# A change to a kernel

A Trainium2 kernel in raw Bass. Each change is traced through the code before it is run; then its result is given, and at the end why.

## The inputs

From the reference program:

~~~python
kernel_name = 'mk_seq_postln_d1_jaxref_r4_80f470'
~~~

The reference program's inputs, by name, type and shape:

~~~text
L0_attn_x: float32 [1, 4096, 256]
L0_attn_Wq: float32 [256, 256]
L0_attn_Aq: float32 [256, 8]
L0_attn_Bq: float32 [8, 256]
L0_attn_Wk: float32 [256, 256]
L0_attn_Ak: float32 [256, 8]
L0_attn_Bk: float32 [8, 256]
L0_attn_Wv: float32 [256, 256]
L0_attn_Av: float32 [256, 8]
L0_attn_Bv: float32 [8, 256]
L0_attn_Wp: float32 [256, 256]
L0_ffn_Wg: float32 [256, 8]
L0_ffn_W1: float32 [8, 256, 1024]
L0_ffn_b1: float32 [8, 1024]
L0_ffn_W2: float32 [8, 1024, 256]
L0_ffn_b2: float32 [8, 256]
~~~

## The kernel

This version passes the check below. Parts that the changes do not touch are left out, as marked.

~~~python
import math
from collections import deque, namedtuple
from contextlib import ExitStack
import numpy as np
import concourse.bass as bass
from concourse import mybir
F32 = mybir.dt.float32
F16 = mybir.dt.float16
BF16 = mybir.dt.bfloat16
I32 = mybir.dt.int32
U32 = mybir.dt.uint32
ACT = mybir.ActivationFunctionType
ALU = mybir.AluOpType
AX = mybir.AxisListType
P = 128
T = 4096
D = 256
H = 16
DH = D // H
G = 4
NG = H // G
QB = 512
NB = T // QB
KT = QB // P
# ... lines 25 to 36 left out
SCALE = 256.0
# ... lines 38 to 42 left out
F_BIAS = 16 * len(FPARTS)
FROWS = F_BIAS + 3
HALF = 64
NP_ = H // 2
VW = DH + 1
E = 8
# ... lines 49 to 66 left out
FIRST_PAIR = [next(i for i in range(NP_) if PAIR_TILES[i] > KT * b) for b in range(NB)]
assert sorted(TILES) == TILES
COLS = 4
# ... lines 70 to 74 left out
def columns():
    cols = [[] for _ in range(COLS)]
# ... lines 77 to 96 left out
def plan():
    cols = columns()
    steps, jobs, p, masks, exps, copied = [], [], 0, 0, 0, 0
    stores = [0] * ACCS
    for t in range(max(map(len, cols))):
        step, ended = [], []
# ... lines 103 to 132 left out
LAG = 2
RING = 4
SLOTS_S = 3
ACCS = 4
STEPS, JOBS = plan()
UNITS = [u for s in STEPS for u in s if u]
N_STEPS = len(STEPS)
# ... lines 140 to 142 left out
    for _t, _s in enumerate(STEPS):
        if _s[_c % 2] and _c // 2 in _s[_c % 2].tiles and _s[_c % 2].tiles[_c // 2].first:
            FREED[_t, _c] = max([j.copied for j in JOBS if j.end < _t and any(c == _c for c, _, _ in j.heads)], default=0)
N_TURNS = N_STEPS + LAG
STORE_AT = {t: [j for j in JOBS if j.end + LAG == t] for t in range(N_TURNS)}
BLOCK_END = {b: max(j.end + LAG for j in JOBS if any(of == b for _, of, _ in j.heads)) for b in range(NB)}
TILE_ORDER = (2, 3, 0, 1)
WEIGHT_ORDER = (1, 0, 2)
BLOCK_TURNS = {b: [t for t in range(N_STEPS) for u in STEPS[t] if u and any(a.b == b for a in u.tiles.values())] for b in range(NB)}
FIRST_TURN = {b: min(BLOCK_TURNS[b]) for b in range(NB)}
LAST_TURN = {b: max(BLOCK_TURNS[b]) for b in range(NB)}
# ... lines 154 to 180 stand in the diff
        if _p[2:] == (0, 0):
            for _k in range(4):
                SPLIT_X_AT[_t - 5 + _k] = (_p[1], _k)
        if _p[2:] == (1, 1):
            KEYS_AT[_t + 3] = _p[1]
        if _p[2:] == (3, 1):
            QUERIES_AT[max(_t + 3, LAST_TURN[_p[1] - 2] + 1)] = _p[1]
            assert _t + 8 <= FIRST_TURN[_p[1]]
    if _p[0] == "value" and _p[2] == KT - 1 and _p[1] + 2 < NB:
        X_AT[_t + 1] = _p[1] + 2
assert len(KEYS_AT) == len(QUERIES_AT) == NB - 2 and len(SPLIT_X_AT) == 4 * (NB - 2) and min(SPLIT_X_AT) >= 0
# ... lines 192 to 224 stand in the diff
assert all(z - a >= 2 for a, z in zip(PIECES, PIECES[1:]))
BEFORE = {z: PIECE_AT[a] for a, z in zip(PIECES, PIECES[1:])}
CLEAR_X_AT = {8 + 11 * (4 * k + i): (k, a, z) for k in range(4) for i, (a, z) in enumerate(((0, 4), (4, 8), (8, 12), (12, ROWS_X)))}
assert max(CLEAR_X_AT) < min(SCATTER_AT) - 5
def alone(eng):
    eng.sem_inc(PASSED["sem"], 1)
PASSED = {}
class Chain:
    def __init__(self, eng, sem, base, steps):
        self.eng, self.sem, self.base, self.steps, self.n = eng, sem, base, steps, 0
    def did(self, ins):
        self.n += 1
        ins.then_inc(self.sem, 1)
    def wait(self):
        self.eng.wait_ge(self.sem, self.base + self.n)
    def end(self):
# ... lines 241 to 243 left out
def build(nc, io):
    with ExitStack() as ctx:
        def sb(name, shape, dt, c=ctx):
            return c.enter_context(nc.sbuf_tensor(name, shape, dt))
        def psum(name, shape, dt, c):
            return c.enter_context(nc.psum_tensor(name, shape, dt))
        def sem(name):
            return ctx.enter_context(nc.semaphore(name))
        def dram(name, shape, dt):
            return nc.dram_tensor(name, shape, dt, kind="Internal").ap()
        attnT = dram("attnT", (2 * D, T), F32)
        sums = dram("sums", (2 * H, T), F32)
# ... lines 256 to 258 left out
        flag = sb("flag", [1, 1], I32)
        x1_all = sb("x1_all", [P, NB, KT, D], F32)
        dest_all = sb("dest_all", [P, NB, KT * 2], U32)
        PASSED["sem"] = sem("passed")
        with ExitStack() as mid:
            r = Router(io, lambda n, sh, dt: sb(n, sh, dt, mid), sem, attnT, sums, inverse, slots_x, result, x1_all, dest_all)
            out_stored = [sem(f"out_stored{k}") for k in range(ACCS)]
# ... lines 266 to 272 stand in the diff
    def __init__(s, words):
        s.words, s.used = words, 0
# ... lines 275 to 283 left out
class Operands:
    def __init__(o, sb, sem):
        pairs = [NP_ - FIRST_PAIR[b] for b in range(NB)]
        o.mem = sb("kop", [P, sum(pairs) * QB], F16)
        o.k = [o.mem[0:HALF + FROWS, sum(pairs[:b]) * QB:sum(pairs[:b + 1]) * QB].rearrange("p (i t) -> p i t", t=QB)
               for b in range(NB)]
        o.q = sb("qop", [HALF + FROWS, 2, NP_, QB], F16)
        o.v = sb("v_aug", [P, T // P, H, VW], F32)
        o.k_loaded = [sem(f"k_loaded{u}") for u in range(2)]
        o.q_rows = sem("q_rows")
        o.q_loaded = [sem(f"q_loaded{u}") for u in range(2)]
    def key(o, e, h, kt):
# ... lines 296 to 302 left out
        for s, (_, pk) in enumerate(FPARTS):
# ... lines 304 to 307 left out
    def load_bias(o, eng, bias, b):
        src = bias[b].rearrange("(i e) a t -> e a i t", e=2)
        for e in range(2):
            eng.dma_start(o.k[b][HALF * e + F_BIAS:HALF * e + FROWS], src[e][:, FIRST_PAIR[b]:]).then_inc(o.k_loaded[b % 2], 16)
    def load_queries(o, eng, fparts, b):
        for s, (pq, _) in enumerate(FPARTS):
# ... lines 314 to 317 left out
class Project:
# ... lines 319 to 323 left out
    def __init__(j, io, sb, sem, dram, flag, o, r, spare, first):
        j.io, j.flag, j.o, j.r = io, flag, o, r
# ... lines 326 to 330 left out
        j.sq = sb("sq", [P, 4, QB], BF16)
# ... lines 332 to 342 left out
        j.less = sb("less", [P, 2, 1], F32)
        j.hsel = sb("hsel", [P, 32], BF16)
# ... lines 345 to 352 stand in the diff
        j.w_loaded = sem("w_loaded")
        j.hsel_set = sem("hsel_set")
# ... lines 355 to 368 left out
        j.stored = [sem(f"stored{m}") for m in range(4)]
# ... lines 370 to 374 left out
        j.bnd_step = sem("bnd_step")
# ... lines 376 to 403 left out
        for a, z, to in j.ROWS[m % 2]:
# ... lines 405 to 409 left out
        for h, to in (SWAPPED, SWAPPED[::-1]):
# ... lines 411 to 433 left out
    def pe_half(j, pe, n, k, h, out):
        m, cols = TILE_ORDER[k], slice(h * (QB // 2), (h + 1) * (QB // 2))
# ... lines 436 to 491 left out
        c.did(dve.scalar_tensor_tensor(out=f[:, 1], in0=j.bias_in[:, 0], scalar=-OFFSET, in1=f[:, 0], op0=ALU.add, op1=ALU.add))
# ... lines 493 to 495 left out
        c.did(dve.scalar_tensor_tensor(out=f[:, 0], in0=h[:, 0], scalar=-1.0 / BIAS_UP[0], in1=f[:, 1], op0=ALU.mult, op1=ALU.add))
# ... lines 497 to 499 left out
        c.did(dve.scalar_tensor_tensor(out=f[:, 1], in0=h[:, 1], scalar=-1.0 / BIAS_UP[1], in1=f[:, 0], op0=ALU.mult, op1=ALU.add))
# ... lines 501 to 503 left out
    def dve_weights(j, dve, banks):
        dve.wait_ge(j.w_scaled, 2)
        for i, m in enumerate(WEIGHT_ORDER):
            dve.wait_ge(j.lora_mm, i + 1)
            scale = (0.25 * SCALE, SCALE, 1.0)[m]
# ... lines 509 to 544 left out
    def dve_half(j, dve, n, k, h, bank):
        m, cols = TILE_ORDER[k], slice(h * (QB // 2), (h + 1) * (QB // 2))
        head = j.part[:, m, 0, cols]
        dve.wait_ge(j.proj_mm, j.done(n, k, h))
        dve.wait_ge(j.stored[m], j.stores(m, n))
# ... lines 550 to 557 left out
    def dve_parts(j, dve, m, head, low, sq, bank):
# ... lines 559 to 563 left out
        dve.tensor_tensor(sq, head, head, ALU.mult).then_inc(j.sq_done, 1)
    def dve_norm(j, dve, n, bank):
        dve.wait_ge(j.norm_mm, n + 1)
        dve.tensor_reduce(j.nmax[:, n:n + 1], bank, AX.X, ALU.max).then_inc(j.norm_max, 1)
    def dve_value(j, dve, n, s, bank):
        dve.wait_ge(j.v_mm, n * KT + s + 1)
        dve.tensor_copy(j.o.v[:, n * KT + s, :, 0:DH], bank[:, 0:D].rearrange("p (h d) -> p h d", h=H)).then_inc(j.v_out, 1)
        dve.tensor_copy(j.r.xg[:, n * KT + s], bank[:, D:D + E]).then_inc(j.v_out, 1)
    def dve_peak(j, dve):
        dve.wait_ge(j.norm_max, NB)
        dve.wait_ge(j.peaks, 2 * (NB - 1))
        dve.tensor_reduce(j.nm[:], j.nmax[:], AX.X, ALU.max).then_inc(j.bnd_step, 1)
        for k in range(2):
            dve.tensor_reduce(j.pm[:, k:k + 1], j.peak[:, k], AX.X, (ALU.max, ALU.min)[k]).then_inc(j.bnd_step, 1)
        dve.wait_ge(j.bnd_step, 3)
        dve.scalar_tensor_tensor(out=j.pm[:, 0:1], in0=j.pm[:, 1:2], scalar=-1.0, in1=j.pm[:, 0:1], op0=ALU.mult,
                                 op1=ALU.max).then_inc(j.bnd_step, 1)
# ... lines 581 to 587 stand in the diff
        dve.tensor_tensor(bnd[:, 0:2], heads[:, 0:2], heads[:, 2:4], ALU.mult).then_inc(j.bnd_step, 1)
# ... lines 589 to 595 stand in the diff
        dve.tensor_scalar(j.flag[:], j.one[:, 1:2], -1.0, 1.0, ALU.mult, ALU.add).then_inc(j.bnd_step, 1)
    def flag_of(j, eng):
        eng.wait_ge(j.bnd_step, 11)
        return eng.value_load(j.flag[0:1, 0:1], min_val=0, max_val=1)
class General:
    UNITS = 2 * KT
    def __init__(y, nc, io, sem, dram, attnT, sums, j, o, prob, ps_s, ps_o, r):
        WIDE = T + QB - P
        y.nc, y.io, y.attnT, y.sums, y.j, y.o = nc, io, attnT, sums, j, o
# ... lines 605 to 617 left out
        y.acc = mem.take([P, QB], F32)
# ... lines 619 to 622 left out
        y.rows = mem.take([3 * KT * G, P], BF16)
# ... lines 624 to 630 left out
        y.scattered = sem("g_scattered")
# ... lines 632 to 636 left out
        y.stored = sem("g_stored")
# ... lines 638 to 679 left out
        for s, (_, pk) in enumerate(PAIRS):
# ... lines 681 to 685 left out
        for s, (pq, _) in enumerate(PAIRS):
# ... lines 687 to 736 left out
    def tensor(y, pe, flag):
        OFF = T - P
        with pe.If(flag):
# ... lines 740 to 750 left out
            with pe.Fori(0, NG) as g:
                pe.wait_ge(y.m_kload, g * (16 * LOADS) + 16 * LOADS)
                alone(pe)
                with pe.Fori(0, NB) as b:
                    pe.wait_ge(y.m_qload, (g * NB + b) * (16 * (LOADS - 1)) + 16 * (LOADS - 1))
                    alone(pe)
                    with pe.Fori(0, b + 1) as j:
                        here = y.nc.s_assert_within(OFF + j * QB - b * QB, P * (KT - 1), OFF, skip_runtime_bounds_check_because="j is at most b")
                        for n in range(y.UNITS):
                            qt, half = n // 2, n % 2
# ... lines 761 to 815 left out
    def vector(y, dve, flag):
        with dve.If(flag):
            y.enter(dve)
            dve.memset(y.ps_o[:], 0.0).then_inc(y.a_step, 1)
            for n in range(4 * NB):
                scale = 1.0 / SCALE
# ... lines 822 to 832 left out
            with dve.Fori(0, NG) as g:
                with dve.Fori(0, NB) as b:
# ... lines 835 to 837 left out
                    with dve.Fori(0, b + 1) as j:
                        n0 = (y.chunks(g, b) + j) * y.UNITS
                        dve.wait_ge(y.m_run, (y.chunks(g, b) + j) + B + 1)
                        for n in range(y.UNITS):
                            qt, half = n // 2, n % 2
# ... lines 843 to 887 left out
    def scalar(y, act, flag):
        with act.If(flag):
            y.enter(act)
            with act.Fori(0, NG) as g:
                with act.Fori(0, NB) as b:
                    B = g * NB + b
                    act.wait_ge(y.m_T, B + 2)
                    act.wait_ge(y.m_out, B * 192 + 192)
                    act.activation(y.rows[:], y.ps_t, ACT.Identity).then_inc(y.m_rows, 1)
                    act.wait_ge(y.m_rows, B + 2)
                    dst = y.shift.rearrange("(g h) a t -> g a h t", h=G)
                    for a in range(3):
                        for qt in range(KT):
                            r0 = a * KT * G + qt * G
                            act.dma_start(dst[g, a, :, bass.ds(b * QB + qt * P, P)],
                                          y.rows[r0:r0 + G, :]).then_inc(y.m_out, 16)
            def tile(t, r, diag):
                q0 = r * P if diag else 0
                act.wait_ge(y.a_scores, t + (r + 1))
                act.wait_ge(y.a_pv, t + (r + 1))
                alone(act)
                act.activation(y.prob[:, :, q0:], y.ps_m[:, :, q0:], ACT.Exp).then_inc(y.a_exp, 1)
            with act.Fori(0, NG) as g:
                for b in range(NB):
                    t0 = tiles_before(g, b)
                    if b >= 1:
                        with act.Fori(0, b) as j:
                            for r in range(KT):
                                tile(t0 + j * KT, r, False)
                    for r in range(KT):
                        tile(t0 + KT * b, r, True)
            act.wait_ge(y.m_out, 192 * (NG * NB + 1))
            y.attended(act)
            for n in range(NB - 1):
                y.r.act_gate(act, n)
            y.leave(act)
# ... lines 924 to 939 left out
def attend(nc, io, sb, psum, sem, dram, attnT, sums, flag, slots_x, r, out_stored):
    with ExitStack() as st:
        o = Operands(lambda n, sh, dt: sb(n, sh, dt, st), sem)
        prob = sb("prob", [P, RING, 2, 2, QB], F32, st)
        acc = sb("acc", [P, ACCS, QB], F32, st)
# ... lines 945 to 953 left out
        evicted = sem("evicted")
# ... lines 955 to 957 left out
        j = Project(io, lambda n, sh, dt: sb(n, sh, dt, st), sem, dram, flag, o, r,
                    Space(r.x1[:, 2:].rearrange("p n t d -> p (n t d)")), Space(words))
        last = Space(o.mem[:, (o.mem.shape[1] - QB * (NP_ - FIRST_PAIR[NB - 1])):].bitcast(F32))
        r.wpn, r.ones_f = last.take([P, 2, D], F32), last.take([P, P], F32)
        y = General(nc, io, sem, dram, attnT, sums, j, o, words, ps_s, ps_r, r)
# ... lines 963 to 965 left out
        with nc.Block() as block:
            @block.sync
            def _(sp):
# ... lines 969 to 981 left out
                r.load_constants(sp)
                for t in range(N_TURNS):
# ... lines 984 to 991 stand in the diff
                    if piece[0] == "half" and piece[3] == 1:
                        j.store(sp, piece[1], piece[2])
# ... lines 994 to 1003 left out
                    if t == FLAG_TURN:
                        f = j.flag_of(sp)
                        y.sync(sp, f, masked, mask_count)
                        r.load_last_x(sp)
# ... lines 1008 to 1014 stand in the diff
                        b = LOAD_AT[t]
                        for k in range(ACCS):
                            done = [job.stores for job in JOBS if job.number % ACCS == k and any(of == b for _, of, _ in job.heads)]
                            if done:
                                sp.wait_ge(out_stored[k], max(done))
# ... lines 1020 to 1023 left out
            def _(pe):
# ... lines 1025 to 1088 left out
                def piece(kind, n=0, k=0, h=0):
# ... lines 1090 to 1122 left out
            def _(act):
# ... lines 1124 to 1130 left out
                for k in range(4):
                    j.act_head(act, 1, k, banks(k))
                for s in range(KT):
# ... lines 1134 to 1140 stand in the diff
                        act.wait_ge(pv_done, t - RING + 1)
                    for n, u in enumerate(STEPS[t]):
                        if u:
                            act.wait_ge(scores, u.p + 1)
                            for e, z in runs(u.tiles):
# ... lines 1146 to 1151 stand in the diff
                pool.wait_ge(j.q_row_set, 3)
                for u in range(2):
                    for e in range(2):
                        for a in range(3):
                            row = HALF * e + F_BIAS + a
                            pool.dma_start(o.q[row:row + 1, u], j.q_row[:, a:a + 1].broadcast_to([1, NP_, QB])).then_inc(o.q_rows, 16)
# ... lines 1158 to 1162 left out
                for t in range(N_STEPS):
# ... lines 1164 to 1173 left out
                    if t in CLEAR_X_AT:
                        k, a, z = CLEAR_X_AT[t]
                        pool.dma_start(slots[k, :, a:z], empty[:].unsqueeze(1).broadcast_to([P, z - a, ROW])).then_inc(x_cleared, 16)
# ... lines 1177 to 1184 left out
            def _(dve):
# ... lines 1186 to 1197 left out
                def evict(job):
                    dve.wait_ge(pv_done, job.end + 1)
                    a = job.number % ACCS
                    held = job.stores - 32 * len(job.heads)
                    if held:
                        dve.wait_ge(out_stored[a], held)
                    for first, past in job.copies:
                        rows = slice(32 * first, 32 * past)
                        dve.tensor_copy(acc[rows, a], ps_o[rows]).then_inc(evicted, 1)
                choice = None
                for t in range(N_TURNS):
# ... lines 1209 to 1228 left out
                    for job in STORE_AT[t]:
                        evict(job)
                    if t in SPLIT_X_AT:
                        j.dve_split_x(dve, *SPLIT_X_AT[t])
                    if t == SETUP_TURN - 2:
                        r.dve_constants(dve)
                    if t in INVERT_AT:
# ... lines 1236 to 1241 stand in the diff
                        next(choice)
RSQRT_MAGIC = 0x5F3759DF
NEWTON = 3
RSQRT_STEPS = 3 + 3 * NEWTON
def rsqrt_guess(c, var, tmp):
    dve = c.eng
    v, _, _, a, b = tmp
# ... lines 1249 to 1254 left out
def newton(c, k, tmp, out):
    dve = c.eng
    v, sq, half, a, b = tmp
    root = (b, a)[k % 2]
    to = out if k == NEWTON - 1 else (a, b)[k % 2]
    c.did(dve.tensor_tensor(sq, root, root, ALU.mult))
    c.wait()
    c.did(dve.scalar_tensor_tensor(out=half, in0=sq, scalar=-0.5, in1=v, op0=ALU.mult, op1=ALU.mult))
    c.wait()
    c.did(dve.scalar_tensor_tensor(out=to, in0=half, scalar=1.5, in1=root, op0=ALU.add, op1=ALU.mult))
    c.wait()
def rsqrt_pieces(c, var, tmp, out):
    dve = c.eng
    v, sq, half, a, b = tmp
# ... lines 1269 to 1277 left out
    for k in range(NEWTON):
        root, to = ((b, a)[k % 2], out if k == NEWTON - 1 else (a, b)[k % 2])
# ... lines 1280 to 1283 left out
        c.did(dve.scalar_tensor_tensor(out=half, in0=sq, scalar=-0.5, in1=v, op0=ALU.mult, op1=ALU.mult))
        yield
        c.wait()
        c.did(dve.scalar_tensor_tensor(out=to, in0=half, scalar=1.5, in1=root, op0=ALU.add, op1=ALU.mult))
        yield
class Router:
    STEPS = 4 + 4 + RSQRT_STEPS + 3 + 4 + 4 + 1 + 1 + 2 + 3 + 1 + 1 + 1 + 1
    CONSTANTS = 7
# ... lines 1292 to 1298 stand in the diff
        r.xg = sb("xg", [P, NB * KT, E], F32)
        r.xsplit = sb("xsplit", [P, KT, ROW], F32)
# ... lines 1301 to 1306 left out
        r.before = sb("before", [P, P], BF16)
# ... lines 1308 to 1311 left out
        r.tmp = sb("tmp", [P, 5, KT], F32)
        r.rstd = sb("rstd", [P, KT], F32)
# ... lines 1314 to 1320 stand in the diff
        r.hot = sb("hot", [P, KT, 2, E], F32)
        r.counts = sb("counts", [P, KT, E], BF16)
# ... lines 1323 to 1326 left out
        r.row = sb("row", [P, KT * 2], F32)
# ... lines 1328 to 1339 left out
        r.spread = sem("spread")
        r.sums_loaded = sem("sums_loaded")
        r.inverted = sem("inverted")
        r.inverse_stored = sem("inverse_stored")
        r.scaled = sem("scaled")
        r.setup_mm = sem("setup_mm")
        r.setup_done = sem("setup_done")
        r.y_mm = sem("y_mm")
        r.summed = sem("summed")
        r.logits_out = sem("logits_out")
        r.step = sem("r_step")
# ... lines 1351 to 1355 left out
        r.scattered = sem("scattered")
# ... lines 1357 to 1361 left out
        r.early_loaded = sem("early_loaded")
        r.last_loaded = sem("last_loaded")
# ... lines 1364 to 1371 left out
    def load(r, sp, n, f):
        cols = slice(n * QB, (n + 1) * QB)
        if n >= 2:
            sp.wait_ge(r.y_mm, (n - 1) * KT)
# ... lines 1376 to 1379 left out
        else:
            sp.wait_ge(r.spread, n * KT)
        sp.dma_start(r.compact[:], r.sums[bass.ds(f * H, H), cols].rearrange("h (c t) -> h c t", t=H * QB // P)
                     ).then_inc(r.sums_loaded, 16)
        for c in range(2):
            sp.dma_start(r.aT[:, n % 2, c], r.attnT[bass.ds(f * D + c * P, P), cols]).then_inc(r.loaded[n % 2], 16)
        x = r.io["x"].rearrange("(n t p) d -> n p t d", t=KT, p=P)
# ... lines 1387 to 1403 stand in the diff
        sp.wait_ge(r.inverse_stored, 16 * (n + 1))
        for c in range(2):
            sp.dma_start(r.total[0:P:DH, c], r.inverse[c * (H // 2):(c + 1) * (H // 2)]).then_inc(r.loaded[n % 2], 16)
# ... lines 1407 to 1416 left out
    def pe_tile(r, pe, n, s, out):
        i = n * KT + s
        pe.wait_ge(r.scaled, i + 1)
# ... lines 1420 to 1429 left out
        mm.then_inc(r.y_mm, 1)
# ... lines 1431 to 1434 left out
    def dve_constants(r, dve):
        dve.memset(r.total[:], 1.0).then_inc(r.total_set, 1)
# ... lines 1437 to 1443 left out
    def invert(r, dve, n):
        dve.wait_ge(r.sums_loaded, 16 * (n + 1))
        dve.reciprocal(r.compact[:], r.compact[:]).then_inc(r.inverted, 1)
    def scale(r, dve, n, s):
        i, cols = n * KT + s, slice(s * P, (s + 1) * P)
        if s == 0:
# ... lines 1450 to 1456 stand in the diff
        dve.wait_ge(r.y_mm, n * KT + s + 1)
        dve.tensor_tensor(r.slogit[:, s], bank[:, D:D + E], r.xg[:, n * KT + s], ALU.add).then_inc(r.logits_out, 1)
        dve.tensor_tensor(r.x1[:, n % 2, s], bank[:, 0:D], r.x1[:, n % 2, s], ALU.add).then_inc(r.summed, 1)
    def choose(r, dve, n, scattered):
        c = Chain(dve, r.step, n * r.STEPS, r.STEPS)
# ... lines 1462 to 1485 left out
        mean = r.mv[:, :, 0:1].broadcast_to([P, KT, E])
        c.did(dve.tensor_tensor(r.shiftl[:], mean, r.wsum[:].unsqueeze(1).broadcast_to([P, KT, E]), ALU.mult))
        c.wait()
# ... lines 1489 to 1503 stand in the diff
        c.wait()
        c.did(dve.tensor_tensor(r.hot[:], r.iota[:], r.chosen[:].unsqueeze(3).broadcast_to([P, KT, 2, E]), ALU.is_equal))
# ... lines 1506 to 1516 left out
        if n >= 1:
            dve.wait_ge(scattered, n * KT * 2 * 16)
        dve.tensor_copy(r.xsplit[:, :, D:D + 1], r.number2[:, n].unsqueeze(2)).then_inc(r.tags, 1)
# ... lines 1520 to 1525 left out
    def place_rows(r, dve, c, n, bank):
        dve.wait_ge(r.c_mm, n + 1)
        ahead = bank[:, 0:KT * E].rearrange("p (s e) -> p s e", s=KT)
        dve.tensor_tensor(r.place[:], r.hot[:], ahead.unsqueeze(2).broadcast_to([P, KT, 2, E]), ALU.mult).then_inc(r.placed, 1)
# ... lines 1530 to 1533 left out
        c.did(dve.scalar_tensor_tensor(out=r.row[:], in0=r.chosen[:].rearrange("p s k -> p (s k)"),
                                       scalar=float(CAP), in1=r.pos[:], op0=ALU.mult, op1=ALU.add))
        c.wait()
        c.did(dve.scalar_tensor_tensor(out=r.row2[:], in0=r.row[:], scalar=-float(DROPPED), in1=r.keep[:],
                                       op0=ALU.add, op1=ALU.mult))
        c.wait()
        dve.tensor_scalar(r.dest_all[:, n], r.row2[:], float(DROPPED), None, ALU.add).then_inc(r.dest_done, 1)
    def weigh(r, dve, n):
# ... lines 1542 to 1545 left out
        dve.reciprocal(first, r.gsum[:].unsqueeze(2)).then_inc(r.gates, 1)
        dve.wait_ge(r.gates, 2 * n + 1)
        dve.tensor_tensor(second, r.gexp[:, n % 2].unsqueeze(2), first, ALU.mult).then_inc(r.gates, 1)
    def dve_begin(r, dve):
        dve.memset(r.total[:], 1.0).then_inc(r.total_set, 1)
        dve.memset(r.run[:], 0.0).then_inc(r.ones_done, 2)
    def restart(r, pool):
        for signal in (*r.loaded, r.split_high, r.split_low, r.tags, r.ones_done, r.total_set, r.spread, r.sums_loaded, r.inverted,
# ... lines 1554 to 1556 left out
            pool.sem_clear(signal)
    def split(r, pool, n, scattered):
        pool.wait_ge(r.x1_done, (n + 1) * KT)
        if n >= 1:
            pool.wait_ge(scattered, n * KT * 2 * 16)
# ... lines 1562 to 1572 left out
    def scatter_rows(r, pool, n, m, scattered):
        pool.indirect_dma_start(
            out=r.slots_x, out_offset=bass.IndirectOffsetOnAxis(ap=r.dest_all[:, n, m:m + 1], axis=0),
            in_=r.xsplit[:, m // 2], in_offset=None, bounds_check=SLOTS - 1,
            oob_is_err=False).then_inc(scattered, 16)
    def pool_end(r, pool):
        pool.wait_ge(r.scattered, (NB - 1) * KT * 2 * 16)
# ... lines 1580 to 1582 left out
    def store_base(r, sp, n):
        sp.wait_ge(r.x1_done, (n + 1) * KT)
        sp.dma_start(r.result.rearrange("(n s p) d -> n p s d", s=KT, p=P)[n], r.x1[:, n % 2]).then_inc(r.base_stored, 16)
# ... lines 1586 to 1594 stand in the diff
        l.choice = sem("last_choice")
        l.root = sem("last_root")
# ... lines 1597 to 1606 stand in the diff
        r.store_base(sp, l.N)
        sp.wait_ge(r.scattered, NB * KT * 2 * 16)
    def tensor(l, pe, out, count, warm):
# ... lines 1610 to 1637 stand in the diff
        dve.bn_stats(r.stats[:, s], r.x1[:, l.N % 2, s]).then_inc(l.stats_done, 1)
    def roots(l, dve):
        r = l.r
        c = Chain(dve, l.root, 0, RSQRT_STEPS + 1)
        yield from rsqrt_pieces(c, r.mv[:, :, 1], [r.tmp[:, k] for k in range(5)], r.rstd[:])
        c.wait()
        c.did(dve.scalar_tensor_tensor(out=l.nmr[:], in0=r.mv[:, :, 0], scalar=-1.0, in1=r.rstd[:], op0=ALU.mult, op1=ALU.mult))
        c.end()
        yield
    def choices(l, dve):
# ... lines 1648 to 1676 left out
        for s in range(1, KT):
            c.wait()
            ahead = dve.tensor_tensor(r.ahead[:, s], r.ahead[:, s - 1], r.counts[:, s - 1], ALU.add)
            if s < KT - 1:
                c.did(ahead)
            else:
                ahead.then_inc(r.count_done, 1)
            yield
# ... lines 1685 to 1694 stand in the diff
        r.dve_tile(dve, n, KT - 1, out[:, KT - 1])
        l.stats(dve, KT - 1)
# ... lines 1697 to 1701 left out
        for _ in l.choices(dve):
            next(roots, None)
        for _ in roots:
            pass
        dve.tensor_tensor(l.drop[:], r.top[:, :, 1], r.top[:, :, 0], ALU.subtract).then_inc(l.applied, 1)
        dve.wait_ge(l.applied, 1)
        dve.tensor_tensor(r.gap[:, n % 2], l.drop[:], r.rstd[:], ALU.mult).then_inc(r.gap_done, 1)
        dve.wait_ge(r.scattered, n * KT * 2 * 16)
        dve.tensor_copy(r.xsplit[:, :, D:D + 1], r.number2[:, n].unsqueeze(2)).then_inc(r.tags, 1)
        dve.tensor_copy(r.xsplit[:, :, D + 1:D + 2], r.chosen[:, :, 0:1]).then_inc(r.tags, 1)
        c = Chain(dve, r.step, n * r.STEPS, 4)
        r.place_rows(dve, c, n, count)
        c.end()
        r.weigh(dve, n)
# ... lines 1716 to 1721 stand in the diff
        r, n = l.r, l.N
        for k in range(2):
            x.weights_high(act, 0, 0, 0, k)
        act.wait_ge(l.root, RSQRT_STEPS + 1)
        act.wait_ge(r.scattered, n * KT * 2 * 16)
        for s in range(KT):
            act.activation(r.x1[:, n % 2, s], r.x1[:, n % 2, s], ACT.Identity, scale=r.rstd[:, s:s + 1],
                           bias=l.nmr[:, s:s + 1]).then_inc(r.x1_done, 1)
            if s == 0:
                r.act_gate(act, n)
            act.wait_ge(r.x1_done, n * KT + s + 1)
            act.activation(r.high[:, s], r.x1[:, n % 2, s], ACT.Identity).then_inc(r.split_high, 1)
    def gpsimd(l, pool):
        r, n = l.r, l.N
        for m in range(2 * KT):
            if m == 0:
                pool.wait_ge(r.dest_done, n + 1)
                pool.wait_ge(r.tags, 2 * n + 2)
                pool.wait_ge(r.gates, 2 * n + 2)
            pool.wait_ge(r.split_low, n + m // 2 + 1)
            alone(pool)
            r.scatter_rows(pool, n, m, r.scattered)
SB = [(0, 3), (3, 6), (6, ST)]
class Experts:
    def __init__(x, sb, sem):
        x.sb, x.sem = sb, sem
        x.w1 = sb("w1", [P, 2, 2, HID], F32)
        x.w2 = sb("w2", [P, 2, HC, D], F32)
        x.w1s = sb("w1s", [P, 2, 2, 2, HID], BF16)
        x.w2s = sb("w2s", [P, 2, 2, HC, D], BF16)
        x.b1 = sb("b1", [P, E, HC], F32)
        x.b2 = sb("b2", [P, E, D], F32)
        x.expert = sb("expert_no", [P, E, ST], F32)
        x.ident = sb("ident5", [P, P], BF16)
        x.const = sem("e_const")
        x.w_loaded = [sem(f"we_loaded{u}") for u in range(2)]
        x.ye_mm = sem("ye_mm")
        x.wh = sem("w_high")
        x.ws = sem("w_split")
    def load_constants(x, sp, io):
# ... lines 1762 to 1764 left out
        for e in range(E):
            sp.dma_start(x.b2[:, e], io["b2"][e:e + 1].broadcast_to([P, D])).then_inc(x.const, 16)
# ... lines 1767 to 1775 left out
    def weights_low(x, eng, e, u, k):
        src, dst = ((x.w1, x.w1s), (x.w2, x.w2s))[k]
        eng.wait_ge(x.wh, e * 2 + (k + 1))
        alone(eng)
        eng.tensor_tensor(dst[:, u, 1], src[:, u], dst[:, u, 0], ALU.subtract).then_inc(x.ws, 1)
def experts(nc, io, psum, slots_x, result, X, r, z, last):
    sb, sem = X.sb, X.sem
    w1s, w2s, b1, b2, ident, ws, ye_mm = X.w1s, X.w2s, X.b1, X.b2, X.ident, X.ws, X.ye_mm
    with ExitStack() as st:
        warm = sb("warm5", [1, 1], F32)
# ... lines 1786 to 1831 left out
        with nc.Block() as block:
            @block.sync
            def _(sp):
# ... lines 1835 to 1854 left out
            def _(pool):
# ... lines 1856 to 1868 left out
                def one(e, i, u, ahead):
# ... lines 1870 to 1878 left out
            def _(pe):
                last.tensor(pe, ps_h, ps_y[:, 0], ps_y[:, 1])
                pe.wait_ge(X.const, 16 * (E + 3))
                def transpose(e, i, u, k):
# ... lines 1883 to 1889 left out
                    rows = xe[0:n, u, k, 0:D].bitcast(BF16)
# ... lines 1891 to 1918 left out
                def one(e, i, u, ahead):
# ... lines 1920 to 1939 left out
            def _(act):
# ... lines 1941 to 1950 left out
                def one(e, i, u, ahead):
# ... lines 1952 to 1978 left out
            def _(dve):
# ... lines 1980 to 2020 left out
                def one(e, i, u, ahead):
# ... lines 2022 to 2034 left out
class Combine:
    GROUPS = [(0, 1), (2, 3), (4, 5), (6,), (7,)]
    WIDEST = 2
    def __init__(z, io, sb, sem, x1_all, result):
        z.z = x1_all
        z.stats = sb("statsc", [P, 2, z.WIDEST, KT, 6], F32)
        z.mv = sb("mvc", [P, NB, KT, 2], F32)
        z.tmp = sb("tmpc", [P, 5, z.WIDEST, KT], F32)
        z.rstd = sb("rstdc", [P, NB, KT], F32)
        z.nmr = sb("nmr", [P, NB, KT], F32)
        z.src = result.rearrange("(n p s) d -> n p s d", p=P, s=KT)
        z.dst = io["out"].rearrange("o (n p s) d -> (o n) p s d", p=P, s=KT)
        z.loaded = [sem(f"z_loaded{n}") for n in range(NB)]
        z.step = sem("c_step")
        z.spread_step = sem("spread_step")
        z.scales = sem("scales")
        z.applied = sem("applied")
        z.applied_last = sem("applied_last")
        z.stored = sem("out_stored")
# ... lines 2054 to 2062 left out
    def scalar(z, act):
        for g, blocks in enumerate(z.GROUPS):
            act.wait_ge(z.scales, g + 1)
            for n in blocks:
                for s in range(KT if g < len(z.GROUPS) - 1 else KT // 2):
                    act.activation(z.z[:, n, s], z.z[:, n, s], ACT.Identity, scale=z.rstd[:, n, s:s + 1],
                                   bias=z.nmr[:, n, s:s + 1]).then_inc(z.applied, 1)
    def vector(z, dve):
# ... lines 2071 to 2074 left out
        for g, blocks in enumerate(z.GROUPS):
# ... lines 2076 to 2078 left out
            rstd = z.rstd[:, n0:n0 + w]
# ... lines 2080 to 2096 left out
    def spread(z, d, g):
# ... lines 2098 to 2135 left out
def kernel(**inputs):
# ... lines 2137 to 2151 left out
    io = {k: nc.dram_tensor("in_" + k, v.shape, mybir.dt.from_np(v.dtype), kind="ExternalInput").ap()
          for k, v in arrays.items()}
    io["out"] = nc.dram_tensor("out_0", (1, T, D), F32, kind="ExternalOutput").ap()
# ... lines 2155 to 2157 left out
~~~

## The check

Each version is built for the chip and then run in the instruction-level simulator with its race detector on. The run must end, and the outputs must be finite and agree with the reference within bounds. A version can fail by a data race, a semaphore race, a deadlock, NaN or inf, wrong values, a read of memory that it has not written, or a refusal by the build. The simulator fills memory that was never written with NaN and refuses most reads of bytes that still belong to an earlier tile.

## Change 1, to the kernel above

~~~diff
--- before.py
+++ after.py
@@ -154,27 +154,40 @@
 DIAG_TURN = {b: min(t for t in BLOCK_TURNS[b] for u in STEPS[t] if u and any(a.b == b and a.diag for a in u.tiles.values()))
              for b in range(NB)}
 assert all(LAST_TURN[b] < FIRST_TURN[b + 2] for b in range(NB - 2))
-def projections():
-    due = []
-    for n in range(2, NB):
-        due += [(FIRST_TURN[n] - 9, ("half", n, k, h)) for k in range(4) for h in range(2)]
-        due += [(FIRST_TURN[n] - 7, ("norm", n))]
-        due += [(DIAG_TURN[n] - 3, ("value", n, s)) for s in range(KT)]
-    due.sort(key=lambda d: d[0])
-    at, begin, i = {}, 5, 0
-    while i < len(due):
-        z = min(range(i, len(due)), key=lambda z: ((due[z][0] - begin) / (z + 1 - i), -z))
-        for k in range(i, z + 1):
-            at[begin + (due[z][0] - begin) * (k - i) // (z + 1 - i)] = due[k][1]
-        begin, i = due[z][0], z + 1
-    assert len(at) == len(due)
-    return at
-PIECE_AT = projections()
-def free_turn(t, piece):
-    while any(k in PIECE_AT for k in (t - 1, t, t + 1)):
-        t += 1
-    PIECE_AT[t] = piece
-    return t
+HALF_AT = {2: (6, 8, 10, 12, 16, 18, 22, 26),
+           3: (45, 47, 50, 54, 57, 59, 62, 66),
+           4: (87, 89, 94, 96, 98, 103, 105, 110),
+           5: (135, 139, 146, 148, 152, 155, 159, 164),
+           6: (193, 199, 206, 209, 214, 220, 223, 230),
+           7: (267, 269, 272, 279, 283, 290, 299, 304)}
+NORM_AT = {2: 30, 3: 68, 4: 115, 5: 168, 6: 234, 7: 308}
+VALUE_AT = {2: (34, 36, 38, 42),
+            3: (71, 74, 80, 83),
+            4: (119, 122, 126, 128),
+            5: (177, 180, 182, 189),
+            6: (240, 244, 248, 253),
+            7: (314, 321, 330, 339)}
+ROUTE_AT = {0: (162, 166, 170, 173),
+            1: (195, 197, 201, 204),
+            2: (228, 232, 236, 238),
+            3: (256, 259, 262, 264),
+            4: (286, 288, 293, 296),
+            5: (317, 319, 323, 325),
+            6: (348, 350, 353, 356)}
+COUNT_AT = {0: 186, 1: 216, 2: 250, 3: 276, 4: 310, 5: 337, 6: 368}
+SETUP_TURN, BOUND_TURN = 76, 341
+PIECE_AT = {SETUP_TURN: ("setup",), BOUND_TURN: ("bound",)}
+for _n in range(2, NB):
+    PIECE_AT.update({t: ("half", _n, i // 2, i % 2) for i, t in enumerate(HALF_AT[_n])})
+    PIECE_AT[NORM_AT[_n]] = ("norm", _n)
+    PIECE_AT.update({t: ("value", _n, s) for s, t in enumerate(VALUE_AT[_n])})
+    _turns = HALF_AT[_n] + (NORM_AT[_n],) + VALUE_AT[_n]
+    assert sorted(_turns) == list(_turns) and VALUE_AT[_n - 1][-1] < _turns[0] if _n > 2 else _turns[0] >= 5
+    assert VALUE_AT[_n][-1] <= DIAG_TURN[_n] - 3
+for _n in range(NB - 1):
+    PIECE_AT.update({t: ("route", _n, s) for s, t in enumerate(ROUTE_AT[_n])})
+    PIECE_AT[COUNT_AT[_n]] = ("count", _n)
+assert len(PIECE_AT) == 2 + 13 * (NB - 2) + 5 * (NB - 1) and BOUND_TURN > NORM_AT[NB - 1] + 1
 X_AT, SPLIT_X_AT, KEYS_AT, QUERIES_AT = {}, {}, {}, {}
 for _t, _p in sorted(PIECE_AT.items()):
     if _p[0] == "half":
@@ -192,33 +205,32 @@
 CHOICES = 8
 ROUTE_TURNS = 31
 LOAD_AT, INVERT_AT, SPREAD_AT, SCALE_AT, CHOOSE_AT, SPLIT_AT, BASE_AT, GATE_AT, SCATTER_AT = ({} for _ in range(9))
-BOUND_TURN = free_turn(max(PIECE_AT) + 3, ("bound",))
-SETUP_TURN = free_turn(60, ("setup",))
 for _n in range(NB - 1):
     _load = BLOCK_END[NB - 2] - ROUTE_TURNS * (NB - 2 - _n)
     assert _load >= BLOCK_END[_n] and _load > SETUP_TURN
     LOAD_AT[_load] = _n
     INVERT_AT[_load + 4] = _n
     SPREAD_AT[_load + 6] = _n
-    _t = _load + 10
-    for _s in range(KT):
-        SCALE_AT[_t] = (_n, _s)
-        _t = free_turn(_t + 2, ("route", _n, _s))
-    _t += 2
+    assert ROUTE_AT[_n][0] >= _load + 12
+    for _s, _t in enumerate(ROUTE_AT[_n]):
+        SCALE_AT[_t - 2] = (_n, _s)
+    _t = ROUTE_AT[_n][-1] + 2
     for _k in range(CHOICES):
         CHOOSE_AT[_t + _k] = (_n, _k)
     SPLIT_AT[_t + 6] = _n
     BASE_AT[_t + 8] = _n
     GATE_AT[_t + 8] = _n
-    _t = free_turn(_t + CHOICES, ("count", _n))
+    assert COUNT_AT[_n] >= _t + CHOICES
     for _k in range(2 * KT):
-        SCATTER_AT[_t + 2 + _k] = (_n, _k)
+        SCATTER_AT[COUNT_AT[_n] + 2 + _k] = (_n, _k)
 assert len(LOAD_AT) == NB - 1 and len(SCALE_AT) == KT * (NB - 1) and len(CHOOSE_AT) == CHOICES * (NB - 1)
 assert len(SCATTER_AT) == 2 * KT * (NB - 1)
 FLAG_TURN = max(max(SCATTER_AT), BOUND_TURN) + 3
 assert FLAG_TURN < BLOCK_END[NB - 1]
 EARLY_TURN = max(j.end + LAG for j in JOBS if any(b == NB - 1 and h >= H // 2 for _, b, h in j.heads)) + 1
-assert FLAG_TURN < EARLY_TURN < N_TURNS - 8
+EARLY_SCALE_AT = {EARLY_TURN + 4 + _s: _s for _s in range(KT)}
+assert FLAG_TURN < EARLY_TURN and max(EARLY_SCALE_AT) < N_TURNS
+assert all(j.end + LAG > FLAG_TURN for j in JOBS for _, b, h in j.heads if b == NB - 1 and h < H // 2)
 def stores_until(end):
     return [max([j.stores for j in JOBS if j.number % ACCS == k and j.end <= end], default=0) for k in range(ACCS)]
 PIECES = sorted(PIECE_AT)
@@ -266,7 +278,7 @@
             attend(nc, io, sb, psum, sem, dram, attnT, sums, flag, slots_x, r, out_stored)
             with ExitStack() as st:
                 x = Experts(lambda n, sh, dt: sb(n, sh, dt, st), sem)
-                last = Last(r, flag, out_stored, lambda n, sh, dt: sb(n, sh, dt, st), sem)
+                last = Last(r, out_stored, lambda n, sh, dt: sb(n, sh, dt, st), sem)
                 z = Combine(io, lambda n, sh, dt: sb(n, sh, dt, st), sem, x1_all, result)
                 experts(nc, io, psum, slots_x, result, x, r, z, last)
 class Space:
@@ -345,8 +357,8 @@
         j.ident = sb("ident", [P, P], F32)
         j.nmax = sb("nmax", [P, NB], F32)
         j.nm = sb("nm", [P, 1], F32)
-        j.row = sb("norm_row", [1, 2, P], F32)
-        j.bnd = sb("bnd", [1, 48 + P], F32)
+        j.row = j.sq[0:1, 0].bitcast(F32).rearrange("p (a n) -> p a n", a=2)
+        j.bnd = j.sq[0:1, 1].bitcast(F32)[:, 0:48 + P]
         j.one = sb("one", [1, 2], F32)
         j.warm = sb("warm", [1, 1], F32)
         j.lora_loaded = sem("lora_loaded")
@@ -581,7 +593,7 @@
     def dve_bound(j, dve, bank):
         limit = 0.99 * BOUND * BOUND * SCALE ** 4
         dve.wait_ge(j.bnd_T, 1)
-        dve.tensor_copy(j.row[:].rearrange("p a n -> p (a n)"), bank[0:1, 0:2 * P]).then_inc(j.bnd_step, 1)
+        dve.tensor_copy(j.row.rearrange("p a n -> p (a n)"), bank[0:1, 0:2 * P]).then_inc(j.bnd_step, 1)
         dve.wait_ge(j.bnd_step, 5)
         heads = j.row[:, 0].rearrange("p (m j) -> p m j", m=4)[:, :, 0:8]
         bnd = j.bnd[:, 0:48].rearrange("p (m j) -> p m j", j=8)
@@ -589,7 +601,7 @@
         dve.tensor_scalar(bnd[:, 2:6], heads, limit / (NORM2 * SCALE * SCALE), None, ALU.mult).then_inc(j.bnd_step, 1)
         dve.tensor_scalar(j.bnd[:, 48:], j.row[:, 1], limit / LARGEST, None, ALU.mult).then_inc(j.bnd_step, 1)
         dve.wait_ge(j.bnd_step, 8)
-        dve.tensor_reduce(j.one[:, 0:1], j.bnd[:], AX.X, ALU.max).then_inc(j.bnd_step, 1)
+        dve.tensor_reduce(j.one[:, 0:1], j.bnd, AX.X, ALU.max).then_inc(j.bnd_step, 1)
         dve.wait_ge(j.bnd_step, 9)
         dve.tensor_scalar(j.one[:, 1:2], j.one[:, 0:1], limit, None, ALU.is_le).then_inc(j.bnd_step, 1)
         dve.wait_ge(j.bnd_step, 10)
@@ -984,8 +996,12 @@
                     for job in STORE_AT[t]:
                         sp.wait_ge(evicted, job.copied)
                         a = job.number % ACCS
-                        for c, b, h in job.heads:
+                        for i, (c, b, h) in enumerate(job.heads):
                             cols, row = slice(b * QB, (b + 1) * QB), 32 * c
+                            if b == NB - 1 and h < H // 2:
+                                if t < N_TURNS - 1 or i % 2 == 0:
+                                    r.take_last(sp, f, h, acc[row:row + DH, a], acc[row + DH:row + VW, a], out_stored[a])
+                                continue
                             sp.dma_start(attnT[h * DH:(h + 1) * DH, cols], acc[row:row + DH, a]).then_inc(out_stored[a], 16)
                             sp.dma_start(sums[h:h + 1, cols], acc[row + DH:row + VW, a]).then_inc(out_stored[a], 16)
                     piece = PIECE_AT.get(t, ("none",))
@@ -1008,7 +1024,8 @@
                     if t == EARLY_TURN:
                         for k, n in enumerate(stores_until(EARLY_TURN - LAG - 1)):
                             sp.wait_ge(out_stored[k], n)
-                        r.load_last(sp, 1, f, r.early_loaded)
+                        r.load_early(sp, f)
+                        r.load_general(sp, f)
                     if t in BASE_AT:
                         r.store_base(sp, BASE_AT[t])
                     if t in LOAD_AT:
@@ -1134,7 +1151,8 @@
                     j.act_value(act, 1, s, banks(4 + s % 2))
                 for t in range(N_STEPS):
                     if t == FLAG_TURN:
-                        y.scalar(act, j.flag_of(act))
+                        f = j.flag_of(act)
+                        y.scalar(act, f)
                     if t in GATE_AT:
                         r.act_gate(act, GATE_AT[t])
                     if t >= RING:
@@ -1146,6 +1164,11 @@
                                 q0 = u.tiles[e].q0
                                 act.activation(prob[:, t % RING, n, e:z, q0:], ps_s[:, u.p % SLOTS_S, e:z, q0:],
                                                ACT.Exp, scale=1.0 / (SCALE * SCALE)).then_inc(exp_done, 1)
+                for job in STORE_AT[N_TURNS - 1]:
+                    act.wait_ge(evicted, job.copied)
+                    a = job.number % ACCS
+                    for c, b, h in job.heads[1::2]:
+                        r.take_last(act, f, h, acc[32 * c:32 * c + DH, a], acc[32 * c + DH:32 * c + VW, a], out_stored[a])
             @block.gpsimd
             def _(pool):
                 pool.memset(j.hsel[:], 0.0).then_inc(j.hsel_set, 1)
@@ -1236,6 +1259,8 @@
                         r.invert(dve, INVERT_AT[t])
                     if t in SCALE_AT:
                         r.scale(dve, *SCALE_AT[t])
+                    if t in EARLY_SCALE_AT:
+                        r.scale_last(dve, 1, EARLY_SCALE_AT[t])
                     if t in CHOOSE_AT:
                         n, k = CHOOSE_AT[t]
                         choice = choice if k else r.choose(dve, n, r.scattered)
@@ -1292,7 +1317,7 @@
     def __init__(r, io, sb, sem, attnT, sums, inverse, slots_x, result, x1_all, dest_all):
         r.io, r.attnT, r.sums, r.slots_x, r.result, r.x1, r.dest_all = io, attnT, sums, slots_x, result, x1_all, dest_all
         r.aT = sb("aT", [P, 2, 2, QB], F32)
-        r.total = sb("total", [P, 2, QB], F32)
+        r.total = sb("total", [P, 3, QB], F32)
         r.den = sb("den", [P, 2, 2, P], F32)
         r.compact = sb("compact", [P, H * QB // P], F32)
         r.inverse = inverse
@@ -1314,7 +1339,6 @@
         r.slogit = sb("slogit", [P, KT, E], F32)
         r.shiftl = sb("shiftl", [P, KT, E], F32)
         r.clogit = sb("clogit", [P, KT, E], F32)
-        r.logit = sb("logit", [P, KT, E], F32)
         r.top = sb("top", [P, KT, 8], F32)
         r.topi = sb("topi", [P, KT, 8], U32)
         r.chosen = sb("chosen", [P, KT, 2], F32)
@@ -1387,17 +1411,40 @@
         sp.dma_start(r.x1[:, n % 2], x[n]).then_inc(r.loaded[n % 2], 16)
     def load_last_x(r, sp):
         n = NB - 1
-        sp.wait_ge(r.y_mm, (n - 1) * KT)
+        sp.wait_ge(r.y_mm, n * KT)
+        sp.wait_ge(r.spread, n * KT)
         sp.wait_ge(r.split_low, n - 1)
         sp.wait_ge(r.base_stored, 16 * (n - 1))
         x = r.io["x"].rearrange("(n t p) d -> n p t d", t=KT, p=P)
         sp.dma_start(r.x1[:, n % 2], x[n]).then_inc(r.last_loaded, 16)
-    def load_last(r, sp, c, f, signal):
+    def load_early(r, sp, f):
+        n, c = NB - 1, 1
+        cols = slice(n * QB, (n + 1) * QB)
+        sp.dma_start(r.total[0:P:DH, c], r.sums[bass.ds(f * H + c * (H // 2), H // 2), cols]).then_inc(r.early_loaded, 16)
+        sp.dma_start(r.aT[:, n % 2, c], r.attnT[bass.ds(f * D + c * P, P), cols]).then_inc(r.early_loaded, 16)
+    def load_general(r, sp, f):
         n = NB - 1
-        cols = slice(n * QB, (n + 1) * QB)
-        sp.wait_ge(r.spread, n * KT)
-        sp.dma_start(r.total[0:P:DH, c], r.sums[bass.ds(f * H + c * (H // 2), H // 2), cols]).then_inc(signal, 16)
-        sp.dma_start(r.aT[:, n % 2, c], r.attnT[bass.ds(f * D + c * P, P), cols]).then_inc(signal, 16)
+        cols = bass.ds(f * (n * QB), QB)
+        sp.dma_start(r.total[0:P:DH, bass.ds(2 - 2 * f, 1)], r.sums[bass.ds(f * H, H // 2), cols].unsqueeze(1)).then_inc(r.last_loaded, 16)
+        sp.dma_start(r.aT[:, bass.ds(f, 1), 0], r.attnT[bass.ds(f * D, P), cols].unsqueeze(1)).then_inc(r.last_loaded, 16)
+    def take_last(r, eng, f, h, rows, total, signal):
+        n = NB - 1
+        eng.dma_start(r.aT[h * DH:(h + 1) * DH, bass.ds(1 - f, 1), 0], rows.unsqueeze(1)).then_inc(signal, 16)
+        eng.dma_start(r.total[h * DH:h * DH + 1, bass.ds(2 * f, 1)], total.unsqueeze(1)).then_inc(signal, 16)
+    def scale_last(r, dve, c, s):
+        n = NB - 1
+        u, cols = n % 2, slice(s * P, (s + 1) * P)
+        step = (1 - c) * KT + s
+        if step == 0:
+            dve.wait_ge(r.early_loaded, 32)
+        if step >= 2:
+            dve.wait_ge(r.scaled, n * KT + step - 1)
+        den = r.den[:, s % 2, c:c + 1]
+        dve.stream_shuffle(den, r.total[:, c:c + 1, cols], [0] * DH + [DH] * DH).then_inc(r.spread, 1)
+        dve.wait_ge(r.spread, n * KT + step + 1)
+        dve.reciprocal(den, den).then_inc(r.inverted, 1)
+        dve.wait_ge(r.inverted, n + step + 1)
+        dve.tensor_tensor(r.aT[:, u, c:c + 1, cols], r.aT[:, u, c:c + 1, cols], den, ALU.mult).then_inc(r.scaled, 1)
     def spread_sums(r, sp, n):
         sp.wait_ge(r.inverted, n + 1)
         sp.dma_start(r.inverse.rearrange("h (c t) -> h c t", t=H * QB // P), r.compact[:]).then_inc(r.inverse_stored, 16)
@@ -1450,7 +1497,7 @@
             dve.wait_ge(r.loaded[n % 2], 80 * (n // 2 + 1))
         if i >= 2:
             dve.wait_ge(r.scaled, i - 1)
-        dve.stream_shuffle(r.den[:, s % 2], r.total[:, :, cols], [0] * DH + [DH] * DH).then_inc(r.spread, 1)
+        dve.stream_shuffle(r.den[:, s % 2], r.total[:, 0:2, cols], [0] * DH + [DH] * DH).then_inc(r.spread, 1)
         dve.wait_ge(r.spread, i + 1)
         dve.tensor_tensor(r.aT[:, n % 2, :, cols], r.aT[:, n % 2, :, cols], r.den[:, s % 2], ALU.mult).then_inc(r.scaled, 1)
     def dve_tile(r, dve, n, s, bank):
@@ -1489,15 +1536,15 @@
         dve.wait_ge(r.logits_out, (n + 1) * KT)
         c.did(dve.tensor_tensor(r.clogit[:], r.slogit[:], r.shiftl[:], ALU.subtract))
         c.wait()
-        c.did(dve.tensor_tensor(r.logit[:], r.clogit[:], r.rstd[:].unsqueeze(2).broadcast_to([P, KT, E]), ALU.mult))
+        c.did(dve.tensor_tensor(r.shiftl[:], r.clogit[:], r.rstd[:].unsqueeze(2).broadcast_to([P, KT, E]), ALU.mult))
         yield
         c.wait()
         for s in range(KT):
-            c.did(dve.max(r.top[:, s], r.logit[:, s]))
+            c.did(dve.max(r.top[:, s], r.shiftl[:, s]))
         c.wait()
         dve.tensor_tensor(r.gap[:, n % 2], r.top[:, :, 1], r.top[:, :, 0], ALU.subtract).then_inc(r.gap_done, 1)
         for s in range(KT):
-            c.did(dve.max_index(r.topi[:, s], r.top[:, s], r.logit[:, s]))
+            c.did(dve.max_index(r.topi[:, s], r.top[:, s], r.shiftl[:, s]))
         c.wait()
         c.did(dve.tensor_copy(r.chosen[:], r.topi[:, :, 0:2]))
         yield
@@ -1586,9 +1633,8 @@
 class Last:
     N = NB - 1
     BASE = (NB - 1) * KT
-    WARM = 14
-    def __init__(l, r, flag, out_stored, sb, sem):
-        l.r, l.flag, l.out_stored = r, flag, out_stored
+    def __init__(l, r, out_stored, sb, sem):
+        l.r, l.out_stored = r, out_stored
         l.nmr = sb("last_nmr", [P, KT], F32)
         l.drop = sb("last_drop", [P, KT], F32)
         l.stats_done = sem("last_stats")
@@ -1597,10 +1643,6 @@
         l.applied = sem("last_applied")
     def sync(l, sp, x, io):
         r = l.r
-        f = sp.value_load(l.flag[0:1, 0:1], min_val=0, max_val=1)
-        for k, n in enumerate(stores_until(N_STEPS)):
-            sp.wait_ge(l.out_stored[k], n)
-        r.load_last(sp, 0, f, r.last_loaded)
         x.load_weights(sp, io, 0, 0)
         x.load_constants(sp, io)
         x.load_weights(sp, io, 1, 1)
@@ -1610,28 +1652,17 @@
         r, u = l.r, l.N % 2
         for c in (1, 0):
             for s in range(KT):
-                pe.wait_ge(r.scaled, l.BASE + (1 - c) * KT + s + 1)
+                if c == 0 or s == 0:
+                    pe.wait_ge(r.scaled, l.BASE + (KT if c == 1 else KT + s + 1))
                 mm = pe.matmul(out[:, s, 0:D + E], r.aT[:, u, c, s * P:(s + 1) * P], r.wp[:, c, :], start=(c == 1), stop=(c == 0))
                 if c == 0:
                     mm.then_inc(r.y_mm, 1)
         r.pe_count(pe, l.N, count[:, 0:KT * E])
-        for _ in range(l.WARM):
-            pe.matmul(warm, r.aT[:, u, 0, 0:P], r.aT[:, u, 0, :], start=True, stop=True)
-    def scale(l, dve, c, s):
-        r, u, cols = l.r, l.N % 2, slice(s * P, (s + 1) * P)
-        step = (1 - c) * KT + s
-        if s == 0:
-            dve.wait_ge(r.early_loaded, 32)
-            if c == 0:
-                dve.wait_ge(r.last_loaded, 48)
-        if step >= 2:
-            dve.wait_ge(r.scaled, l.BASE + step - 1)
-        den = r.den[:, s % 2, c:c + 1]
-        dve.stream_shuffle(den, r.total[:, c:c + 1, cols], [0] * DH + [DH] * DH).then_inc(r.spread, 1)
-        dve.wait_ge(r.spread, l.BASE + step + 1)
-        dve.reciprocal(den, den).then_inc(r.inverted, 1)
-        dve.wait_ge(r.inverted, l.N + step + 1)
-        dve.tensor_tensor(r.aT[:, u, c:c + 1, cols], r.aT[:, u, c:c + 1, cols], den, ALU.mult).then_inc(r.scaled, 1)
+        for m in range(2 * KT + 1):
+            if m >= 1:
+                pe.wait_ge(r.scattered, (l.BASE * 2 + m) * 16)
+            for _ in range(12 if m == 0 else 3 if m < 2 * KT else 6):
+                pe.matmul(warm, r.aT[:, u, 0, 0:P], r.aT[:, u, 0, :], start=True, stop=True)
     def stats(l, dve, s):
         r = l.r
         dve.wait_ge(r.summed, l.BASE + s + 1)
@@ -1685,10 +1716,11 @@
         c.end()
     def vector(l, dve, out, count, x):
         r, n = l.r, l.N
+        dve.wait_ge(r.last_loaded, 48)
+        for k, stored in enumerate(stores_until(N_STEPS)):
+            dve.wait_ge(l.out_stored[k], stored)
         for s in range(KT):
-            l.scale(dve, 1, s)
-        for s in range(KT):
-            l.scale(dve, 0, s)
+            r.scale_last(dve, 0, s)
             if s >= 1:
                 r.dve_tile(dve, n, s - 1, out[:, s - 1])
                 l.stats(dve, s - 1)
@@ -1716,6 +1748,7 @@
         for s in range(KT):
             dve.wait_ge(r.split_high, n + s + 1)
             dve.tensor_tensor(r.low[:, s], r.x1[:, n % 2, s], r.high[:, s], ALU.subtract).then_inc(r.split_low, 1)
+        dve.wait_ge(r.scattered, (n * KT * 2 + 6) * 16)
         for k in range(2):
             x.weights_low(dve, 0, 0, k)
     def scalar(l, act, x):
~~~

### Trace

1. Hunks in order.
- Schedule: fixed turn tables replace `projections()`/`free_turn`; `EARLY_SCALE_AT` is new.
- `Last(r, out_stored, ...)`: flag dropped.
- `j.row`, `j.bnd`: views of `j.sq`, partition 0.
- SP stores: block 7, heads 0-7 go through `take_last` into `aT`/`total`.
- `EARLY_TURN`: `load_early`, `load_general`.
- ACT: keeps `f` and issues the odd heads of the final turn.
- DVE: `scale_last(dve, 1, s)` moves into the attention loop.
- `r.total` has 3 slots; `r.logit` is replaced by `r.shiftl`.
- `load_last_x`: waits for `y_mm` and `spread` 28.
- `Last.sync`: loses its `out_stored` waits; `Last.vector` gains them.
- `Last.tensor`: coarser c=1 wait, and warm matmuls between waits on `scattered`. `weights_low` is held behind `scattered`.

2. Do the tables satisfy the asserts? `ROUTE[-1]+10` gives 183, 214, 248, 274, 306, 335, 366 against `COUNT_AT` 186, 216, 250, 276, 310, 337, 368. All hold. `ROUTE_AT[n][0] >= _load + 12` needs `BLOCK_END[6]` at most 336 (n=0: 162-12+186; n=4: 286-12+62; n=5 and n=6 likewise); n=3 permits 337. Three or more entries meeting at the same number suggests a fitted schedule, but the plan is left out. Merging the crowded stretch: 155, 159, 162, 164, 166, 168, 170, 173, 177, 180, 182, 186, 189, 193, 195, 197, 199, 201, 204, 206. No gap is below 2. Further on, 286, 288, 290, 293, 296, 299, 304, 308, 310, 314, 317, 319, 321, 323, 325, 330, 337, 339, 341, 348 is also clean. The count is 2+78+35=115. `max(CLEAR_X_AT)` = 8+165 = 173, and `min(SCATTER_AT)-5` = 183.

3. Does the new order starve a buffer or an SP wait? Assuming load 0 at 150, load 1 is at 181 with `spread` 4 due from scale turns up to 171; load 3 at 243 needs scales to 236; load 6 at 336 needs 323. All producers have earlier turns. X splits: block 3 at turns 40-43, block 4 at 82-85 after its load at 43, block 7 at 262-265 after `X_AT[190]`. Scatter of block 0 runs 188-195, and choose 1 begins at 206. No cycle appears.

4. `j.row` in `j.sq`: `sq[0:1, 0]` holds 512 bf16 = 256 fp32 = 2x128, and `bnd` needs 176 of 256. Can PE still be reading `sq` for norm 7? `dve_peak` holds `dve.wait_ge(j.norm_max, NB)`, and norm_max 8 follows `dve.wait_ge(j.norm_mm, n + 1)` with n=7. The last half is at 304 and the bound at 341, so no later square overwrites it. Both names are now APs, and the printed uses drop `[:]`. Closed.

5. `shiftl` reuse: `clogit` reads it, then `c.wait()` precedes the write. `max` and `max_index` read `shiftl`, and the next block's write is behind the chain waits. The middle of `Last.choices` is left out; whether it names `r.logit` is not visible. Its later line `l.drop` times `rstd` fits a path that never scales logits.

6. `load_last_x` at `FLAG_TURN` = 377+3 = 380: `y_mm` 28 comes from the piece at 356. After it on SP, aT slots 0 and 1 and all of `total` have lost their block 5 and 6 readers. The strict assert `j.end + LAG > FLAG_TURN` puts every `take_last` after that point and makes `f` defined.

7. Dynamic slots. f=0: `take_last` writes aT slot `1-f`=1, total slot 0; `load_general` writes aT slot 0, total slot 2, from columns 0-511. f=1: `take_last` goes to aT 0, total 2; `load_general` to aT 1, total 0, from columns 3584-4095. The two never overlap. Indices span 0..1 and 0..2 of sizes 2 and 3. Shapes: [16,1,512] from `rows.unsqueeze(1)`, [1,1,512] for the total, and [8,1,512] for `0:P:DH`. Partitions remain in dim 0. `load_early` touches c=1 only.

8. ACT's `take_last` has only `evicted` before it. Are aT slot 1 and total 0 free? The final eviction follows DVE's `wait_ge(r.y_mm, ...)` up to 28 and its own shuffles up to `spread` 28; VectorE is strict FIFO. That is transitive order. Would ACT duplicate a head SP stores? It takes `heads[1::2]` unchecked, but block-7 heads of 8 and above end before `EARLY_TURN`, at least 8 turns before `N_TURNS`, and block 6 ends by 336. SP skips exactly the odd ones.

9. `out_stored[a]` is now incremented by SP and ACT. The Trainium skill's DMA page says only the full count shows that all data landed. `Last.vector` waits for `stores_until(N_STEPS)`, the total, so either order is safe. `last_loaded` 48 = 16+32; `early_loaded` is 32.

10. `scale_last` counts: c=1 steps 0-3 give `spread` 29-32, `inverted` 8-11, `scaled` 29-32; c=0 gives 33-36, 12-15, 33-36. Seven inverts precede, matching `n + step + 1` = 8. The den slots for steps 0 and 1 were read at scaled 27 and 28, both behind y_mm 28. PE waits 32, then 33..36. Closed.

11. Removed SP waits: `x.load_weights` may write while the last DMAs still read `acc`, freed at the end of `attend`. Does it overlap? `acc` follows kop, qop (16 KiB), v_aug (34 KiB) and prob (32 KiB), so it starts at least 82 KiB plus kop into the region. Experts begins with w1, w2, w1s, w2s, b1, b2. HID is left out; at 1024 these take 16+16+16+16+8 KiB, ending near 73 KiB. At 2048 the four weights alone take 128 KiB, and with x1_all (32 KiB) and the router little would be left for the expert tiles. So the early writes land in old kop/qop/v_aug bytes. Offsets rest on allocation order, so some doubt remains.

12. Warm matmuls: PE waits `scattered` at (56+m)*16, m=1..8, and DVE at 62*16, with later scatters in flight. Intermediate counts can be filled by a later DMA's engines. Is anything guarded by them? PE repeats reads of aT, and DVE writes `w1s`/`w2s`, which scatters do not touch; the real guard remains SP's total `NB * KT * 2 * 16`. A strict detector might object. Yet `load_last_x` already waits `base_stored` 96 after store 6 (turn 366) was issued on that queue, the same form in the version that passes. Deadlock: `pe_count` precedes the warms, and split_low, tags, dest and gates are all produced before DVE's new wait, so all 64 scatters can issue.

13. Space: total +2048, logit -128, row -1024, bnd -704: +192 bytes during attention. The overall sum cannot be formed.

14. Forecast: no certain fault is found. The riskiest new access is the `take_last` write into `aT` and `total`, closed by `dve.wait_ge(l.out_stored[k], stored)` and the y_mm/spread waits at 28. Residual doubts are the freed `acc` and the partial `scattered` waits. The version should pass.

Verdict before the run: it passes the check (chance of passing: 72 in 100).

### Result

The version failed with a semaphore race.

~~~text
SemaphoreRace: PE (I-18545) waits for semaphore $125 scattered >= 912, which can be met by Pool (I-18079) (incremented it to 912) and also by Pool (I-18114) (incremented it to 1024): on hardware the wait may pass after either.
~~~

## Trying a fix

The message's 912 is PE's wait in `Last.tensor` for m = 1: (28 * 2 + 1) * 16. Pool's I-18079 brings `scattered` to 912, the first scatter of block 7; I-18114 brings it to 64 * 16 = 1024, the eighth. `Last.gpsimd` issues all eight without waiting for an earlier one's completion, so the later increment is ordered neither after PE's wait nor after the increments counted there. Completions from a later DMA can fill the count. The change added these waits for m = 1 to 7, and the same slip in DVE's 62 * 16 = 992 before `weights_low`. Harmless data does not excuse an ambiguous wait. PE needs ordered pacing: `split_low`, which already gates each pair of scatters. DVE needs the full 1024, which has no uncounted increment; m = 8 already has it.

~~~diff
--- before.py
+++ after.py
@@ -1661,5 +1661,8 @@
         for m in range(2 * KT + 1):
             if m >= 1:
-                pe.wait_ge(r.scattered, (l.BASE * 2 + m) * 16)
+                if m < 2 * KT:
+                    pe.wait_ge(r.split_low, l.N + m // 2 + 1)
+                else:
+                    pe.wait_ge(r.scattered, (l.BASE * 2 + m) * 16)
             for _ in range(12 if m == 0 else 3 if m < 2 * KT else 6):
                 pe.matmul(warm, r.aT[:, u, 0, 0:P], r.aT[:, u, 0, :], start=True, stop=True)
@@ -1749,5 +1752,5 @@
             dve.wait_ge(r.split_high, n + s + 1)
             dve.tensor_tensor(r.low[:, s], r.x1[:, n % 2, s], r.high[:, s], ALU.subtract).then_inc(r.split_low, 1)
-        dve.wait_ge(r.scattered, (n * KT * 2 + 6) * 16)
+        dve.wait_ge(r.scattered, (n + 1) * KT * 2 * 16)
         for k in range(2):
             x.weights_low(dve, 0, 0, k)
~~~

PE now waits for `split_low` 8 to 11, raised in order by DVE's four subtractions, as Pool already does. Both remaining new waits on `scattered` ask for 1024, its total. DVE issues every subtraction before its wait, and no scatter needs `weights_low` or the warm matmuls, so no cycle appears. No memory is added. A second fault hidden by the first, in the freed `acc` or the dynamic loads, is the main risk. Chance of passing: 82 in 100.

The patched version passed the check.

The pass confirms that no race is reported once these waits leave the partial counts; the two hunks were not tested apart, and the patched version was not run on a chip. The patch cures the ambiguity, but PE's warm matmuls for m = 1 to 7 no longer follow landed scatters. "DVE needs the full 1024" overstates it: nothing printed there needs the data landed, and `weights_low` now waits for two scatters more than 992 asked.

## Why change 1 failed

The deciding rule is a settled point of the check: an increment that a wait does not count is safe when ordered after the wait or after the increments counted. Before the change, `Last.tensor` ran its warm matmuls without waits, and `weights_low` had only its `x.wh` wait. By the printed code, an early pass on a chip would shift only timing, so only the checker objects (not run).

The trace in hindsight. Step 12 found the place and said that "Intermediate counts can be filled by a later DMA's engines", then asked only whether data was guarded. The check lists a semaphore race as a failure of its own, so harmlessness could not close it. The step dismissed a strict detector by analogy with the `base_stored` wait of 96 in `load_last_x`. It never showed that the two cases match: those stores are issued from SP, many turns apart, while the eight scatters follow one another on Pool. The printed lines do not settle why that wait is not reported.

The closer comparison was `scattered` itself. `choose` and `split` wait for `n * KT * 2 * 16`, every scatter issued so far, and `split` holds Pool there before the next block's scatters. The new waits below the total of block 7 have no such hold. Step 14 then listed them as a residual doubt below a pass. Its other doubt, the freed `acc`, brought no report in the patched version, which keeps those lines and passes.

To carry over. When a change adds a wait on a DMA semaphore, check that the count covers every DMA that may have been issued on it by then, or that the uncounted ones are ordered after the wait or after the counted ones; a partial count over unordered DMAs is a semaphore race even if the wait only paces work.
